# A change to a kernel

A Trainium2 kernel in raw Bass. Each change is traced through the code before it is run; then its result is given, and at the end why.

## The inputs

The reference program's inputs, by name, type and shape:

~~~text
x: float32 [64, 64, 512]
itok_B_0_6: int32 [64]
L0_cond_W: float32 [512, 512]
L0_cond_A: float32 [8, 16, 512]
L0_cond_Bm: float32 [8, 512, 16]
L0_cond_scalings: float32 [8]
L0_ffn_Wsh_up: float32 [2, 512, 256]
L0_ffn_Wsh_down: float32 [2, 256, 512]
L0_ffn_Wrt_up: float32 [16, 512, 256]
L0_ffn_Wrt_down: float32 [16, 256, 512]
L0_ffn_W_router: float32 [512, 16]
~~~

## The kernel

This version passes the check below. Parts that the changes do not touch are left out, as marked.

~~~python
from contextlib import ExitStack
import concourse.bass as bass
from concourse import mybir
F32 = mybir.dt.float32
BF16 = mybir.dt.bfloat16
F16 = mybir.dt.float16
I32 = mybir.dt.int32
U32 = mybir.dt.uint32
ALU = mybir.AluOpType
ACT = mybir.ActivationFunctionType
AX_X = mybir.AxisListType.X
RMAX = bass.bass_isa.ReduceOp.max
P = 128
B, S, H = 64, 64, 512
TOK = B * S
HK = H // P
# ... lines 17 to 22 stand in the diff
assert AR == P
CHUNK = 256
NT = CHUNK // P
NB = CHUNK // S
NC = TOK // CHUNK
TT = TOK // P
EM = E_SH * DM
# ... lines 30 to 32 left out
NJ = (TOK * K_TOP + E_RT * (P - 1)) // P
NJ_2 = NJ // 2
NJ_ALL = NJ + 1
assert NJ % 2 == 1
GRP = 8
NG = TT // GRP * K_TOP
WU, WD = HK * D, DM * H
UP_HI, UP_LO, DN_HI, DN_LO = 0, WU, 2 * WU, 2 * WU + WD
# ... lines 41 to 43 left out
SCALED = LIN_W, LIN_A, SH_UP, SH_DN, RT_UP, RT_DN, C_EARLY, C_ALL = range(8)
SH_FIRST, SH_REST, ROUTED = range(3)
EXP_ONE = 1 << 23
TOP = 14
BIAS = 127
HEAD = 2 * (TOP + 1) + H.bit_length() - 1 - (TOP + 1)
assert EARLY == NC - EARLY - 4 and EARLY <= A_HALF and NC % 4 == 0 and NC == E_RT and EM == HK and NG == 8
def adaln_moe_kernel(nc, xT, x_rows, idx, WT, AT, BmT, scal, sh_up, sh_dn, rt_w, w_r, out):
    ctx = ExitStack()
    with ctx:
        def sb(name, shape, dt=F32):
            return ctx.enter_context(nc.sbuf_tensor(name, shape, dt))
        def sem(name):
            return ctx.enter_context(nc.semaphore(name))
        def sems(name, n=2):
            return [sem(f"{name}{s}") for s in range(n)]
# ... lines 60 to 68 left out
        w_in = arrived(w_place).rearrange("p (k h) -> p k h", k=HK)
# ... lines 70 to 75 left out
        hid = [sb(f"hid{s}", [P, HK, CHUNK]) for s in range(2)]
# ... lines 77 to 86 left out
        def carve(sizes):
            at, views = 0, []
            for shape, dt in sizes:
                n = 1
                for d in shape:
                    n *= d
                words = n * (4 if dt is F32 else 2) // 4
                v = region[:, at:at + words]
                at += words
                if dt is not F32:
                    v = v.bitcast(dt)
                if len(shape) == 2:
                    v = v.rearrange("p (a b) -> p a b", a=shape[0])
                if len(shape) == 3:
                    v = v.rearrange("p (a b c) -> p a b c", a=shape[0], b=shape[1])
# ... lines 102 to 108 stand in the diff
        assert (2 * GRP * P + 3 * GRP * NJ_ALL) // 2 <= HK * H
        routed_bufs = carve([((H,), F32), ((2, HK, P), F16), ((H,), F32)] * 2)
        xg, xgT, rrow = routed_bufs[0::3], routed_bufs[1::3], routed_bufs[2::3]
        late = rtw[:].rearrange("p e n -> p (e n)").bitcast(F32)
        assert (NC + 4 * K_TOP) * NT * H + (2 * HK + EM) * CHUNK <= E_RT * WE // 2
        def sum_rows(c, n=1):
            return late[:, bass.ds(c * NT * H, n * NT * H)].rearrange("p (t h) -> p t h", h=H)
        def routed_row(slot, r, t):
            at = ((NC + slot * K_TOP + r) * NT + t) * H
            return late[:, at:at + H]
        ident = sb("ident", [P, P])
        lower = sb("lower", [P, P], BF16)
        ones = sb("ones", [P, P], BF16)
        iota_p = xam[1][:].bitcast(F16).rearrange("p (l n) -> p l n", n=GRP // 2)
        iota_e = sb("iota_e", [P, E_RT])
        tok_no = sb("tok_no", [P, TT], F16)
        part_i = sb("part_i", [P, 1], I32)
        part_f = sb("part_f", [P, 1])
        ad_i = sb("ad_i", [P, 1], I32)
        ad_f = sb("ad_f", [P, 1])
        sc_col = sb("sc_col", [P, 1])
        warm = sb("warm", [P, 1])
# ... lines 131 to 137 stand in the diff
        zsum = sb("zsum", [P, TT])
        gate = sb("gate", [P, K_TOP, TT])
        chosen = sb("chosen", [P, K_TOP, TT])
        words = TT * E_RT // 2
        oh = [arena[:, r * words:(r + 1) * words].bitcast(BF16).rearrange("p (t e) -> p t e", t=TT) for r in range(K_TOP + 1)]
        oh_sum = oh.pop()
        at = (K_TOP + 1) * words
        hi_i, lo_i = [arena[:, at + n * K_TOP * TT:at + (n + 1) * K_TOP * TT].bitcast(I32)
                      .rearrange("p (r t) -> p r t", r=K_TOP) for n in range(2)]
        at += 2 * K_TOP * TT
        hi_f, lo_f = [arena[:, at + n * K_TOP * TT // 2:at + (n + 1) * K_TOP * TT // 2].bitcast(F16)
# ... lines 149 to 167 left out
        unscale = sb("unscale", [P, len(SCALED)], I32)
        un_up, to_mid, un_dn = sb("un_up", [P, 3]), sb("to_mid", [P, 3]), sb("un_dn", [P, 3])
        x_max = [sb(f"x_max{s}", [P, 1]) for s in range(2)]
        x_max_all = [sb(f"x_max_all{s}", [P, 1]) for s in range(2)]
        x_expo = [sb(f"x_expo{s}", [P, 1], I32) for s in range(2)]
        x_unscale = [sb(f"x_unscale{s}", [P, 1], I32) for s in range(2)]
        x_scale = [sb(f"x_scale{s}", [P, 1], I32) for s in range(2)]
        un_cond = [sb(f"un_cond{s}", [P, 1]) for s in range(2)]
        w_to_a = sb("w_to_a", [P, 1])
        def col(v, n):
            return v[:, n:n + 1]
# ... lines 179 to 184 stand in the diff
        w_adapters, w_mask, w_cond, w_shared = sem("w_adapters"), sem("w_mask"), sem("w_cond"), sem("w_shared")
        w_loaded = sems("w_loaded", E_RT)
        lot_max_ready, lot_sum_ready, largest_ready, reduced, scale_ready, un_ready = (
            sem("lot_max_ready"), sem("lot_sum_ready"), sem("largest_ready"), sem("reduced"), sem("scale_ready"), sem("un_ready"))
        w_half, w_split, c_chunk_ready = sem("w_half"), sem("w_split"), sem("c_chunk_ready")
        ahead_loaded = sem("ahead_loaded")
        condT_loaded, condT_half, actT_ready = sems("condT_loaded"), sem("condT_half"), sem("actT_ready")
        hid_half, hid_ready = sem("hid_half"), sem("hid_ready")
        xgT_half, midT_half = sem("xgT_half"), sem("midT_half")
        iotas, masks, consts = sem("iotas"), sem("masks"), sem("consts")
        sort_iotas, val_found = sem("sort_iotas"), sem("val_found")
# ... lines 196 to 201 stand in the diff
        xa_ready, xam_ready = sem("xa_ready"), sem("xam_ready")
        cond_ready, rows_ready = sem("cond_ready"), sem("rows_ready")
# ... lines 204 to 209 stand in the diff
        tile_col_ready, tile_row_ready = sem("tile_col_ready"), sem("tile_row_ready")
        place_ready, place_used, sorted_ready = sem("place_ready"), sem("place_used"), sem("sorted_ready")
        up_ready, gelu_ready = sem("up_ready"), sem("gelu_ready")
        down_ready, shared_ready = sem("down_ready"), sem("shared_ready")
        x_loaded, x_last_loaded = sem("x_loaded"), sem("x_last_loaded")
        idx_first, idx_ready = sem("idx_first"), sem("idx_ready")
        xg_loaded = sems("xg_loaded")
        xgT_psum, xgT_ready = sem("xgT_psum"), sem("xgT_ready")
        r_up_ready, r_gelu_ready = sem("r_up_ready"), sem("r_gelu_ready")
        midT_psum, midT_ready = sem("midT_psum"), sem("midT_ready")
        r_dn_ready, rrow_ready = sem("r_dn_ready"), sem("rrow_ready")
        rrow_stored = sems("rrow_stored")
        y_loaded, e_loaded, c_r_loaded = sems("y_loaded"), sems("e_loaded"), sems("c_r_loaded", 4)
        half_weighed, weighed, e_half_weighed, e_weighed = (
            sem("half_weighed"), sem("weighed"), sem("e_half_weighed"), sem("e_weighed"))
        out_stored, e_stored = sem("out_stored"), sem("e_stored")
# ... lines 226 to 238 left out
        def late_condT(s, c=None):
# ... lines 240 to 242 left out
            at = (NC + 4 * K_TOP + s) * NT * H
            return late[:, at:at + HK * CHUNK]
        def late_tmp(s):
            at = (NC + 4 * K_TOP + 2) * NT * H
            return late[:, at:at + EM * CHUNK] if s else tmp[:]
        def by_block(v):
            return v.rearrange("p (k t) -> p k t", k=HK)
        def shared_w(u):
            at, n = ((UP_HI, UP_LO), (DN_HI, DN_LO))[u], (WU, WD)[u]
            return (lambda a: shw[:, :, at[a]:at[a] + n], (arrived(0), spare)[u].rearrange("p (e n) -> p e n", e=E_SH),
                    (SH_UP, SH_DN)[u])
        @block.sync
        def _(sp):
            sp.dma_start(at_in, AT).then_inc(w_adapters, 16)
# ... lines 257 to 263 stand in the diff
            sp.dma_start(spare, sh_dn).then_inc(w_shared, 16)
            sp.wait_ge(act_used, 1)
# ... lines 266 to 274 left out
            def store_cond(c, s):
                sp.wait_ge(rows_ready, NT * c + NT)
                sp.dma_start(chunk_rows(xc_dram, c), rows[s][:]).then_inc(rows_stored[s], 16)
                sp.wait_ge(condT_ready, NT * c + NT)
                sp.dma_start(chunk_T(xcT_dram, c), flat(hid[s][:])).then_inc(condT_stored[s], 16)
# ... lines 280 to 390 left out
            for s in range(2):
                sp.wait_ge(c_r_loaded[2 + s], K_TOP * NT * 16 * (EARLY // 2 + 1))
# ... lines 393 to 400 left out
        def _(pool):
# ... lines 402 to 406 left out
            nc.gpsimd.memset(ident[:], 0.0).then_inc(masks, 1)
# ... lines 408 to 410 left out
            nc.gpsimd.affine_select(out=ident[:], in_=ident[:], compare_op=ALU.not_equal, fill=1.0, base=0,
                                    pattern=[[-1, P]], channel_multiplier=1).then_inc(consts, 1)
            nc.gpsimd.affine_select(out=lower[:], in_=lower[:], compare_op=ALU.is_gt, fill=0.0, base=0,
                                    pattern=[[1, P]], channel_multiplier=-1).then_inc(consts, 1)
# ... lines 415 to 431 stand in the diff
            nc.gpsimd.iota(iota_p, [[1, P], [0, GRP // 2]], base=0, channel_multiplier=0,
                           allow_small_or_imprecise_dtypes=True).then_inc(sort_iotas, 1)
# ... lines 434 to 436 left out
            def gather(i, s, first):
# ... lines 438 to 441 left out
                nc.gpsimd.tensor_copy(slot_idx[s][:], tok[:, bass.ds(j, 1)]).then_inc(copied, 1)
# ... lines 443 to 479 left out
        def _(act):
            def high(dst, src, n):
                nc.scalar.activation(dst, src, ACT.Copy, scale=col(scale, n).bitcast(F32)).then_inc(w_half, 1)
            def high_shared(u):
                part, place, n = shared_w(u)
                nc.scalar.activation(part(0), place, ACT.Copy, scale=col(scale, n).bitcast(F32)).then_inc(w_half, 1)
# ... lines 486 to 490 left out
            def high_condT(c, s, n=C_ALL, early=False, place=None):
# ... lines 492 to 497 left out
                else:
                    act.wait_ge(up_ready, EM * c - EM)
                src, by = place or (early_condT(c) if early else late_condT(s, c)), col(scale, n).bitcast(F32)
                nc.scalar.activation(actT[s][:, 0], by_block(src), ACT.Copy, scale=by).then_inc(condT_half, 1)
            def lot_sums(e):
# ... lines 503 to 507 left out
                for u in range(2):
                    place = rtw[:, 0, u * WU:(u + 1) * WU] if e > 5 else shw[:, u, DN_LO:DN_LO + WD]
                    last = nc.scalar.activation(place, arrived(e + 1)[:, u * WU:(u + 1) * WU], ACT.Abs,
                                                accum_out=lot_max[:, u, e:e + 1])
                last.then_inc(lot_sum_ready, 1)
            def high_linear(dst, src, n):
                nc.scalar.activation(dst, src, ACT.Copy, scale=col(scale, n).bitcast(F32)).then_inc(lin_half, 1)
            def high_x(c, s):
                act.wait_ge(x_scale_ready, c - 1)
                act.wait_ge(act_used, c - 1)
                nc.scalar.activation(xp[s][:, 0], act_in[s][:], ACT.Copy, scale=x_scale[s][:].bitcast(F32)).then_inc(x_half, 1)
            def cond_rows(i, s, first=False):
                c = 2 * i + s
# ... lines 521 to 526 stand in the diff
                        ins = nc.scalar.copy(rows[s][:, t, :], COND[NT * s + t][:])
                    else:
                        ins = nc.scalar.activation(rows[s][:, t, :], COND[NT * s + t][:], ACT.Copy, scale=un_cond[s][:])
                    ins.then_inc(rows_ready, 1)
            def cond_T(c, i, s, first=False):
                if not first:
                    act.wait_ge(condT_stored[s], 16 * i)
                for t in range(NT):
# ... lines 535 to 543 stand in the diff
            high_linear(at_[:, 0], at_in, LIN_A)
            cond_rows(0, 0, first=True)
            high_x(2, 0)
            cond_step(0, 1, first=True)
            high_x(3, 1)
            cond_T(1, 0, 1, first=True)
# ... lines 550 to 560 stand in the diff
                    high_x(2 * i + s + 1, 1 - s)
                    cond_T(2 * i + s - 1, i - 1 + s, 1 - s)
                    if i == 2:
                        lot_sums(5 + 2 * s)
# ... lines 565 to 570 stand in the diff
                if more:
                    high_x(c + 1, 1 - s)
                else:
                    high_condT(0, 0, C_EARLY, early=True)
                    nc.scalar.activation(warm[:], sc_col[:], ACT.Gelu)
# ... lines 576 to 587 stand in the diff
                for s in range(2):
                    routed_step(i, s)
            for s in range(2):
                routed_step(A_HALF - 1, s, more=s == 0)
            def gelus(c, s, n=SH_REST, early=False, blocks=range(EM)):
                if early and c == 0:
                    act.wait_ge(actT_ready, 1)
                else:
                    act.wait_ge(hid_ready, c if early else c - 1)
                place = tmp[:] if early else late_tmp(s)
                for em in blocks:
                    act.wait_ge(up_ready, EM * c + em + 1)
                    nc.scalar.activation(place[:, em * CHUNK:(em + 1) * CHUNK], UP[em % 2][:, 0:CHUNK], ACT.Gelu,
                                         scale=col(un_up, n)).then_inc(gelu_ready, 1)
            def high_hid(c, s, n=SH_REST, early=False):
                place = tmp[:] if early else late_tmp(s)
                if early and c < 2:
# ... lines 605 to 607 left out
                act.wait_ge(gelu_ready, EM * c + EM)
                nc.scalar.activation(hidT[s][:, 0], by_block(place), ACT.Copy, scale=col(to_mid, n)).then_inc(hid_half, 1)
            act.wait_ge(un_ready, 1)
# ... lines 611 to 617 stand in the diff
            gelus(1, 1, SH_FIRST, early=True, blocks=range(1, EM))
            high_hid(1, 1, SH_FIRST, early=True)
            high_condT(3, 1, C_EARLY, early=True)
            act.wait_ge(shifted_ready, 1)
            nc.scalar.activation(lg[:], lg[:], ACT.Exp)
            nc.scalar.activation(best[:, :, 1:2], best[:, :, 1:2], ACT.Exp).then_inc(exp_ready, 1)
            nc.scalar.activation(warm[:], sc_col[:], ACT.Gelu)
            for c in range(2, EARLY):
                gelus(c, c % 2, SH_FIRST, early=True)
                high_hid(c, c % 2, SH_FIRST, early=True)
# ... lines 628 to 630 left out
            def r_gelu(j, s):
                act.wait_ge(r_up_ready, j + 1)
                nc.scalar.activation(mid[s], R_UP[s][:, 0:D], ACT.Gelu, scale=col(un_up, ROUTED)).then_inc(r_gelu_ready, 1)
            def r_high(j, s):
                act.wait_ge(xgT_psum, j + 1)
                nc.scalar.activation(xgT[s][:, 0], R_XT[s][:].rearrange("p (k t) -> p k t", k=HK), ACT.Copy,
                                     scale=col(scale, C_ALL).bitcast(F32)).then_inc(xgT_half, 1)
            def r_rows(j, i, s, first=False):
# ... lines 639 to 641 left out
                nc.scalar.activation(rrow[s], R_DN[s][:], ACT.Copy, scale=col(un_dn, ROUTED)).then_inc(rrow_ready, 1)
# ... lines 643 to 674 left out
        def _(dve):
# ... lines 676 to 679 left out
                dve.wait_ge(v_step, steps[0])
            dve.wait_ge(w_mask, 2 * 16)
            dve.wait_ge(iotas, 3)
# ... lines 683 to 688 stand in the diff
                nc.vector.tensor_tensor(
                    xam[s][:].rearrange("p (b t) -> p b t", b=NB), XA[:, 0:CHUNK].rearrange("p (b t) -> p b t", b=NB),
# ... lines 691 to 709 stand in the diff
                                        apply_absolute_value=True).then_inc(c_chunk_ready, 1)
            def lot_maxima(at):
                e = 4 * at[0] + at[1]
                dve.wait_ge(w_loaded[e], 16)
                nc.vector.tensor_reduce(lot_max[:, :, bass.ds(e, 1)].rearrange("p u a -> p (u a)"),
                                        arrived(e + 1).rearrange("p (u n) -> p u n", u=2), AX_X, ALU.max,
                                        apply_absolute_value=True).then_inc(lot_max_ready, 1)
            def scales(n, a, b):
                dve.wait_ge(reduced, n)
                link(nc.vector.tensor_scalar(expo[:, a:b], largest_all[:, a:b].bitcast(I32), 255 * EXP_ONE, None, ALU.bitwise_and))
                link(nc.vector.tensor_scalar(neg_expo[:, a:b], expo[:, a:b], float(30 * EXP_ONE), -1.0, ALU.max, ALU.mult))
                link(nc.vector.tensor_scalar(unscale[:, a:b], neg_expo[:, a:b], -1.0, float(-TOP * EXP_ONE), ALU.mult, ALU.add))
                nc.vector.tensor_scalar(scale[:, a:b], neg_expo[:, a:b], float((TOP + 2 * BIAS) * EXP_ONE), None,
                                        ALU.add).then_inc(scale_ready, 1)
            def result_scales(n, c, up, dn):
# ... lines 725 to 727 left out
                nc.vector.scalar_tensor_tensor(col(un_dn, n), col(un_up, n), float(1 << HEAD), col(unscale, dn).bitcast(F32),
                                               ALU.mult, ALU.mult).then_inc(un_ready, 1)
            def low(dst, src, n, hi, half):
                dve.wait_ge(w_half, half)
                nc.vector.scalar_tensor_tensor(dst, src, col(scale, n).bitcast(F32), hi, ALU.mult, ALU.subtract).then_inc(w_split, 1)
            def low_routed(e):
                def part(at):
                    return rtw[:, bass.ds(e, 1), at:at + WU].rearrange("p a n -> p (a n)")
                low(part(UP_LO), arrived(e + 1)[:, 0:WU], RT_UP, part(UP_HI), 2 * e + 3)
                low(part(DN_LO), arrived(e + 1)[:, WU:], RT_DN, part(DN_HI), 2 * e + 4)
            def x_largest(i, s):
                dve.wait_ge(act_loaded[s], 16 * (i + 1))
                nc.vector.tensor_reduce(x_max[s][:], flat(act_in[s][:]), AX_X, ALU.max, apply_absolute_value=True).then_inc(x_max_found, 1)
# ... lines 741 to 757 stand in the diff
                part, place, n = shared_w(u)
                if u:
                    dve.wait_ge(lot_sum_ready, 3)
                low(part(1), place, n, part(0), u + 1)
            def search_step(i, s, lots, masked=False):
                c = 2 * i + s
                if not masked:
                    mask_xa(c, s)
                row_max(c - 1, 1 - s)
                x_low(c + 1, 1 - s)
# ... lines 768 to 779 stand in the diff
            mask_xa(0, 0)
            dve.wait_ge(w_cond, 3 * 16)
            dve.wait_ge(w_adapters, 16)
            nc.vector.tensor_reduce(col(largest, LIN_W), arrived(w_place), AX_X, ALU.max, apply_absolute_value=True)
            nc.vector.tensor_reduce(col(largest, LIN_A), arrived(a_place)[:, 0:HK * AR], AX_X, ALU.max,
                                    apply_absolute_value=True).then_inc(largest_ready, 1)
            scales(1, LIN_W, SH_UP)
            dve.wait_ge(w_shared, 2 * 16)
            nc.vector.tensor_reduce(col(largest, SH_UP), arrived(0), AX_X, ALU.max, apply_absolute_value=True)
            nc.vector.tensor_reduce(col(largest, SH_DN), spare, AX_X, ALU.max,
                                    apply_absolute_value=True).then_inc(largest_ready, 1)
            mask_xa(1, 1)
            low_linear(wt[:, 1], w_in, LIN_W, wt[:, 0], 1)
            low_linear(at_[:, 1], at_in, LIN_A, at_[:, 0], 2)
            dve.wait_ge(scale_ready, 1)
# ... lines 795 to 801 stand in the diff
            search_step(1, 1, [(1, 0)])
            for i in range(2, A_HALF // 2):
# ... lines 804 to 810 left out
            nc.vector.tensor_reduce(largest[:, RT_UP:RT_DN + 1], lot_max[:], AX_X, ALU.max)
            nc.vector.tensor_reduce(col(largest, C_EARLY), c_chunk[:, 0:EARLY], AX_X, ALU.max).then_inc(largest_ready, 1)
            scales(3, RT_UP, C_ALL)
            result_scales(SH_FIRST, C_EARLY, SH_UP, SH_DN)
            def low_condT(c, s, place=None, n=C_ALL):
                dve.wait_ge(condT_half, c + 1)
                nc.vector.scalar_tensor_tensor(actT[s][:, 1], by_block(place or late_condT(s, c)), col(scale, n).bitcast(F32),
                                               actT[s][:, 0], ALU.mult, ALU.subtract).then_inc(actT_ready, 1)
            def low_early(c):
                low_condT(c, c % 2, early_condT(c), C_EARLY if c < EARLY else C_ALL)
            def low_early_hid(c):
                dve.wait_ge(hid_half, c + 1)
                nc.vector.scalar_tensor_tensor(hidT[c % 2][:, 1], by_block(tmp[:]), col(to_mid, SH_FIRST),
                                               hidT[c % 2][:, 0], ALU.mult, ALU.subtract).then_inc(hid_ready, 1)
            def add_x(c, tiles=range(NT)):
# ... lines 826 to 832 left out
                for t in tiles:
                    dve.wait_ge(down_ready, NT * c + t + 1)
                    nc.vector.scalar_tensor_tensor(rows[s][:, t, :], DOWN[t][:], col(un_dn, SH_FIRST), x_in[:, t, :],
                                                   ALU.mult, ALU.add).then_inc(shared_ready, 1)
            def low_step(i, s, more=True):
# ... lines 838 to 841 left out
                    x_low(c + 1, 1 - s)
                if more:
# ... lines 844 to 860 stand in the diff
            for r in range(K_TOP):
                link(nc.vector.tensor_tensor(oh[r][:], iota_e[:].unsqueeze(1).to_broadcast([P, TT, E_RT]),
                                             chosen[:, r, :].unsqueeze(2).to_broadcast([P, TT, E_RT]), ALU.is_equal))
            nc.vector.tensor_tensor(oh_sum[:], oh[0][:], oh[1][:], ALU.add).then_inc(onehot_ready, 1)
# ... lines 865 to 867 left out
            src, dst, d = acc0, acc1, 1
            while d < TT:
                nc.vector.tensor_copy(dst[:, 0:d, :], src[:, 0:d, :])
                link(nc.vector.tensor_tensor(dst[:, d:, :], src[:, d:, :], src[:, :TT - d, :], ALU.add))
                if d == 2:
                    link(nc.vector.tensor_tensor(lg[:], lg[:], best[:, :, 0:1].to_broadcast([P, TT, E_RT]), ALU.subtract))
                    nc.vector.tensor_tensor(best[:, :, 1:2], best[:, :, 1:2], best[:, :, 0:1], ALU.subtract).then_inc(shifted_ready, 1)
# ... lines 875 to 877 left out
                src, dst, d = dst, src, 2 * d
# ... lines 879 to 905 left out
            nc.vector.tensor_scalar(tile_col[:], tile_col[:], float(E_RT - 1), None, ALU.min).then_inc(tile_col_ready, 1)
            dve.wait_ge(sort_iotas, 2)
            def places(g):
                i, s = g // 2, g % 2
                at = slice(i * GRP, (i + 1) * GRP)
# ... lines 911 to 920 left out
                nc.vector.tensor_tensor(in_val[s], in_val[s], tok_no[:, at].unsqueeze(1).to_broadcast([P, NJ_ALL, GRP]),
                                        ALU.mult).then_inc(place_ready, 1)
# ... lines 923 to 942 left out
            nc.vector.tensor_scalar(tok[:], INV[:, 0:NJ_ALL], float(TOK // 2), None, ALU.add).then_inc(sorted_ready, 1)
# ... lines 944 to 949 left out
            def low_xgT(j, s):
                dve.wait_ge(xgT_half, j + 1)
                nc.vector.scalar_tensor_tensor(xgT[s][:, 1], R_XT[s][:].rearrange("p (k t) -> p k t", k=HK),
                                               col(scale, C_ALL).bitcast(F32), xgT[s][:, 0], ALU.mult, ALU.subtract).then_inc(xgT_ready, 1)
            def split_midT(j, s):
                dve.wait_ge(midT_psum, j + 1)
                src = R_MT[s][:, 0:D].rearrange("p (m t) -> p m t", m=DM)
                nc.vector.tensor_scalar(midT[s][:, 0], src, col(to_mid, ROUTED), None, ALU.mult).then_inc(midT_half, 1)
                dve.wait_ge(midT_half, j + 1)
                nc.vector.scalar_tensor_tensor(midT[s][:, 1], src, col(to_mid, ROUTED), midT[s][:, 0],
                                               ALU.mult, ALU.subtract).then_inc(midT_ready, 1)
# ... lines 961 to 978 left out
            def low_hid(c, s):
                dve.wait_ge(hid_half, c + 1)
                nc.vector.scalar_tensor_tensor(hidT[s][:, 1], by_block(late_tmp(s)), col(to_mid, SH_REST),
                                               hidT[s][:, 0], ALU.mult, ALU.subtract).then_inc(hid_ready, 1)
            def add_routed(c, r, slot, signal):
                for t in range(NT):
                    y = sum_rows(c)[:, t, :]
                    last = nc.vector.scalar_tensor_tensor(y, routed_row(slot, r, t), gate[:, r, bass.ds(c * NT + t, 1)], y,
                                                          ALU.mult, ALU.add)
                last.then_inc(signal, 1)
            def weigh(c, slot, m, n, half, done):
                dve.wait_ge(c_r_loaded[slot], K_TOP * NT * 16 * m)
# ... lines 991 to 998 left out
            def add_shared(c, first=False):
# ... lines 1000 to 1003 left out
                for t in range(NT):
                    dve.wait_ge(down_ready, NT * c + t + 1)
                    y = sum_rows(c)[:, t, :]
                    nc.vector.scalar_tensor_tensor(y, DOWN[t][:], col(un_dn, SH_REST), y, ALU.mult, ALU.add).then_inc(shared_ready, 1)
# ... lines 1008 to 1032 left out
        def _(pe):
            mm = nc.tensor.matmul
            PASSES = ((0, 0), (0, 1), (1, 0))
            def adapter_inputs(c, i, s, first=False, whole=False):
# ... lines 1037 to 1042 left out
                for k in range(HK):
                    for n, (ap, bp) in enumerate(PASSES[0:1] if whole else PASSES):
                        last = mm(XA[:, 0:CHUNK], at_in[:, k, :] if whole else at_[:, ap, k, :],
                                  act_in[s][:, k, :] if whole else xp[s][:, bp, k, :],
                                  start=(k == 0 and n == 0), stop=(k == HK - 1 and (whole or n == 2)))
                last.then_inc(xa_ready, 1)
            def cond_products(c, s, t, whole=False):
                if not whole:
                    pe.wait_ge(rows_ready, NT * c - 2 * NT + t + 1)
                at = slice(t * P, (t + 1) * P)
                for k in range(HK):
                    for n, (ap, bp) in enumerate(PASSES[0:1] if whole else PASSES):
                        last = mm(COND[NT * s + t][:], act_in[s][:, k, at] if whole else xp[s][:, ap, k, at],
                                  w_in[:, k, :] if whole else wt[:, bp, k, :], start=(k == 0 and n == 0), stop=False)
                if t == NT - 1:
                    last.then_inc(act_used, 1)
            def adapter_products(c, s):
                pe.wait_ge(xam_ready, c + 1)
# ... lines 1061 to 1066 stand in the diff
                        pe.wait_ge(condT_ready, NT * c - NT + t + 1)
                    for k in range(HK):
                        last = nc.tensor.transpose(XPOSE[t][:, k * P:(k + 1) * P], rows[s][:, t, k * P:(k + 1) * P], ident[:])
                    last.then_inc(xpose_ready, 1)
# ... lines 1071 to 1084 stand in the diff
                router_products(c - 1, 1 - s, first)
                adapter_products(c, s)
            pe.wait_ge(w_adapters, 16)
            pe.wait_ge(consts, 2)
            adapter_inputs(0, 0, 0, first=True, whole=True)
            pe.wait_ge(w_cond, 3 * 16)
            for t in range(NT):
# ... lines 1092 to 1097 stand in the diff
                cond_step(2 * i + 1, i, 1)
            def prefix_products():
                pe.wait_ge(onehot_ready, 1)
                mm(PRE[:], lower[:], oh_sum[:].rearrange("p t e -> p (t e)"), start=True, stop=True)
                mm(TOT[:], ones[:], oh_sum[:].rearrange("p t e -> p (t e)"), start=True, stop=True).then_inc(prefix_ready, 1)
            def tile_expert_product():
                pe.wait_ge(tile_col_ready, 1)
                mm(TILE_E[0:1, 0:NJ_ALL + 2], tile_col[:], ident[:, 0:NJ_ALL + 2], start=True, stop=True).then_inc(tile_row_ready, 1)
            def inversion_products(g):
                pe.wait_ge(place_ready, g + 1)
                for n in range(GRP):
                    last = mm(INV[:, 0:NJ_ALL], in_part[g % 2][:, :, n], in_val[g % 2][:, :, n],
                              start=(g == 0 and n == 0), stop=(g == NG - 1 and n == GRP - 1))
                last.then_inc(place_used, 1)
            def shared_up(i, s, first=False, blocks=range(EM)):
                c = 2 * i + s
                pe.wait_ge(actT_ready, c + 1)
                for em in blocks:
                    e, m = em // DM, em % DM
                    if not (first and em < 2):
                        pe.wait_ge(gelu_ready, EM * c + em - 1)
                    for k in range(HK):
                        for n, (wp, xp) in enumerate(PASSES):
                            w0 = (UP_HI, UP_LO)[wp] + k * D + m * P
                            last = mm(UP[em % 2][:, 0:CHUNK], shw[:, e, w0:w0 + P], actT[s][:, xp, k, :],
                                      start=(k == 0 and n == 0), stop=(k == HK - 1 and n == 2))
                    last.then_inc(up_ready, 1)
            def shared_down(i, s, first=False, tiles=range(NT)):
                c = 2 * i + s
                pe.wait_ge(hid_ready, c + 1)
                for t in tiles:
                    if not first:
                        pe.wait_ge(shared_ready, NT * c - NT + t + 1)
                    for em in range(EM):
                        for n, (xp, wp) in enumerate(PASSES):
                            w0 = (DN_HI, DN_LO)[wp] + em % DM * H
                            last = mm(DOWN[t][:], hidT[s][:, xp, em, t * P:(t + 1) * P], shw[:, em // DM, w0:w0 + H],
                                      start=(em == 0 and n == 0), stop=(em == EM - 1 and n == 2))
# ... lines 1136 to 1146 stand in the diff
            shared_down(0, 0, first=True, tiles=range(1))
            shared_up(0, 1, blocks=range(3, EM))
            shared_down(0, 0, first=True, tiles=range(1, NT))
            for t in range(NT):
                shared_up(1, 0, blocks=range(2 * t, 2 * t + 2))
                shared_down(0, 1, tiles=range(t, t + 1))
            tile_expert_product()
            shared_up(1, 1, blocks=range(2))
# ... lines 1155 to 1167 left out
            def r_transpose_x(j, i, s, first=False):
# ... lines 1169 to 1171 left out
                for k in range(HK):
                    last = nc.tensor.transpose(R_XT[s][:, k * P:(k + 1) * P], xg[s][:, k * P:(k + 1) * P], ident[:])
                last.then_inc(xgT_psum, 1)
# ... lines 1175 to 1178 left out
            def r_up(j, s, e, first=False):
# ... lines 1180 to 1182 left out
                for k in range(HK):
                    for n, (xp, wp) in enumerate(PASSES):
                        w0 = (UP_HI, UP_LO)[wp] + k * D
                        last = mm(R_UP[s][:, 0:D], xgT[s][:, xp, k, :], rtw[:, bass.ds(e, 1), w0:w0 + D].rearrange("p a d -> p (a d)"),
                                  start=(k == 0 and n == 0), stop=(k == HK - 1 and n == 2))
                last.then_inc(r_up_ready, 1)
            def r_transpose_mid(j, s, first=False):
# ... lines 1190 to 1192 left out
                for m in range(DM):
                    last = nc.tensor.transpose(R_MT[s][:, m * P:(m + 1) * P], mid[s][:, m * P:(m + 1) * P], ident[:])
                last.then_inc(midT_psum, 1)
            def r_down(j, s, e, first=False):
# ... lines 1197 to 1199 left out
                for m in range(DM):
                    for n, (xp, wp) in enumerate(PASSES):
                        w0 = (DN_HI, DN_LO)[wp] + m * H
                        last = mm(R_DN[s][:], midT[s][:, xp, m, :], rtw[:, bass.ds(e, 1), w0:w0 + H].rearrange("p a h -> p (a h)"),
                                  start=(m == 0 and n == 0), stop=(m == DM - 1 and n == 2))
                last.then_inc(r_dn_ready, 1)
            pe.wait_ge(w_split, SPLITS)
            pe.wait_ge(sorted_ready, 1)
            pe.wait_ge(gelu_ready, EM * EARLY)
# ... lines 1209 to 1256 left out
def kernel(x, itok_B_0_6, L0_cond_W, L0_cond_A, L0_cond_Bm, L0_cond_scalings, L0_ffn_Wsh_up, L0_ffn_Wsh_down,
# ... lines 1258 to 1261 left out
    def blocks(w, e, k, n):
# ... lines 1263 to 1287 left out
~~~

## The check

Each version is built for the chip and then run in the instruction-level simulator with its race detector on. The run must end, and the outputs must be finite and agree with the reference within bounds. A version can fail by a data race, a semaphore race, a deadlock, NaN or inf, wrong values, a read of memory that it has not written, or a refusal by the build. The simulator fills memory that was never written with NaN and refuses most reads of bytes that still belong to an earlier tile.

## Change 1, to the kernel above

~~~diff
--- before.py
+++ after.py
@@ -17,6 +17,7 @@
 D = 256
 DM = D // P
 E_SH, E_RT = 2, 16
+SLOT = P // HK
 K_TOP = 2
 N_AD, RANK = 8, 16
 AR = N_AD * RANK
@@ -102,7 +103,7 @@
                 views.append(v)
             assert at <= HK * H + HK * AR + H + HK * E_RT
             return views
-        wt, at_, bmt, wr = carve([((2, HK, H), F16), ((2, HK, AR), F16), ((H,), F32), ((HK, E_RT), F32)])
+        wt, at_, bmt = carve([((2, HK, H), F16), ((2, HK, AR), F16), ((H,), F32)])
         acc0, acc1, pref = carve([((TT, E_RT), F32)] * 3)
         inv_bufs = carve([((P, GRP), F16), ((NJ_ALL, GRP), F16)] * 2 + [((NJ_ALL, GRP), F16)])
         in_part, in_val, iota_j = inv_bufs[0:4:2], inv_bufs[1:4:2], inv_bufs[4]
@@ -131,7 +132,9 @@
         idx_b = sb("idx_b", [P, B], I32)
         mask = sb("mask", [P, B])
         lg = sb("lg", [P, TT, E_RT])
-        lg_c = [sb(f"lg_c{s}", [P, NT, E_RT]) for s in range(2)]
+        wr = sb("wr", [P, HK, SLOT])
+        fold = sb("fold", [P, E_RT])
+        lg_parts = sb("lg_parts", [P, CHUNK])
         best_c = [sb(f"best_c{s}", [P, NT, 8]) for s in range(2)]
         best_i_c = [sb(f"best_i_c{s}", [P, NT, 8], U32) for s in range(2)]
         best = sb("best", [P, TT, K_TOP])
@@ -179,6 +182,7 @@
         slot_idx = [sb(f"slot_idx{s}", [P, 1], I32) for s in range(2)]
         bank = [ctx.enter_context(nc.psum_tensor(f"bank{i}", [P, 512], F32)) for i in range(8)]
         XA, COND, XPOSE, LOGIT = bank[0], bank[1:3] + bank[6:8], bank[3:5], bank[5]
+        PARTS = XPOSE[0][:, 0:CHUNK]
         PRE, TOT, INV, TILE_E = bank[6], bank[7], bank[0], bank[5]
         UP, DOWN = bank[1:3], bank[3:5]
         R_XT, R_UP, R_MT, R_DN = [bank[0], bank[5]], bank[6:8], bank[2:0:-1], bank[3:5]
@@ -196,6 +200,7 @@
         v_step = sem("v_step")
         lin_half, lin_split = sem("lin_half"), sem("lin_split")
         x_max_found, x_max_ready, x_reduced = sem("x_max_found"), sem("x_max_ready"), sem("x_reduced")
+        x_unscale_ready, un_cond_ready = sem("x_unscale_ready"), sem("un_cond_ready")
         x_expo_ready, x_scale_ready = sem("x_expo_ready"), sem("x_scale_ready")
         x_half, x_split = sem("x_half"), sem("x_split")
         act_loaded, act_used = sems("act_loaded"), sem("act_used")
@@ -204,6 +209,7 @@
         xpose_ready, condT_ready = sem("xpose_ready"), sem("condT_ready")
         rows_stored, condT_stored = sems("rows_stored"), sems("condT_stored")
         logit_ready, logit_copied, best_ready = sem("logit_ready"), sem("logit_copied"), sem("best_ready")
+        parts_ready, parts_copied, fold_ready = sem("parts_ready"), sem("parts_copied"), sem("fold_ready")
         place_found, top_ready = sem("place_found"), sem("top_ready")
         onehot_ready, prefix_ready = sem("onehot_ready"), sem("prefix_ready")
         shifted_ready, exp_ready = sem("shifted_ready"), sem("exp_ready")
@@ -257,7 +263,7 @@
             sp.dma_start(flat(act_in[0][:]), chunk_T(xT, 0)).then_inc(act_loaded[0], 16)
             sp.dma_start(sc_col[:], scal).then_inc(w_mask, 16)
             sp.dma_start(idx_b[:], idx.partition_broadcast(P)).then_inc(w_mask, 16)
-            for dst, src in ((w_in, WT), (bmt, BmT), (wr, w_r)):
+            for dst, src in ((w_in, WT), (bmt, BmT), (wr[:, :, 0:E_RT], w_r)):
                 sp.dma_start(dst, src).then_inc(w_cond, 16)
             sp.dma_start(flat(act_in[1][:]), chunk_T(xT, 1)).then_inc(act_loaded[1], 16)
             sp.dma_start(arrived(0), sh_up).then_inc(w_shared, 16)
@@ -415,17 +421,41 @@
             def reduce_max(n, a, b):
                 pool.wait_ge(largest_ready, n)
                 nc.gpsimd.partition_all_reduce(largest_all[:, a:b], largest[:, a:b], P, RMAX).then_inc(reduced, 1)
-            def x_reduce(c, s):
+            def x_scales(c, s):
                 pool.wait_ge(x_max_ready, c - 1)
                 nc.gpsimd.partition_all_reduce(x_max_all[s][:], x_max[s][:], P, RMAX).then_inc(x_reduced, 1)
+                pool.wait_ge(x_reduced, c - 1)
+                nc.gpsimd.tensor_scalar(x_expo[s][:], x_max_all[s][:].bitcast(I32), float(30 * EXP_ONE), None, ALU.max).then_inc(x_expo_ready, 1)
+                pool.wait_ge(x_expo_ready, c - 1)
+                nc.gpsimd.tensor_scalar(x_unscale[s][:], x_expo[s][:], float(-TOP * EXP_ONE), None, ALU.add).then_inc(x_unscale_ready, 1)
+                nc.gpsimd.tensor_scalar(x_scale[s][:], x_expo[s][:], -1.0, float((TOP + 2 * BIAS) * EXP_ONE),
+                                        ALU.mult, ALU.add).then_inc(x_scale_ready, 1)
+            def result_scale(c, s):
+                pool.wait_ge(x_unscale_ready, c - 1)
+                pool.wait_ge(rows_ready, NT * c - NT)
+                nc.gpsimd.tensor_tensor(un_cond[s][:], x_unscale[s][:].bitcast(F32), col(unscale, LIN_W).bitcast(F32),
+                                        ALU.mult).then_inc(un_cond_ready, 1)
+            def best_places(c, s):
+                pool.wait_ge(place_found, c * NT + NT)
+                nc.gpsimd.tensor_copy(best[:, c * NT:(c + 1) * NT, :], best_c[s][:, :, 0:K_TOP])
+                nc.gpsimd.tensor_copy(chosen[:, :, c * NT:(c + 1) * NT],
+                                      best_i_c[s][:, :, 0:K_TOP].rearrange("p t r -> p r t")).then_inc(top_ready, 1)
             reduce_max(1, LIN_W, SH_UP)
             reduce_max(2, SH_UP, RT_UP)
             pool.wait_ge(scale_ready, 1)
-            for c in range(2, NC):
-                x_reduce(c, c % 2)
-                if c == NC // 2 + 1:
+            x_scales(2, 0)
+            for c in range(1, NC):
+                if c + 1 < NC:
+                    result_scale(c + 1, 1 - c % 2)
+                if c + 2 < NC:
+                    x_scales(c + 2, c % 2)
+                if c + 1 == NC // 2:
                     reduce_max(3, RT_UP, C_ALL)
+                if c > 1:
+                    best_places(c - 2, c % 2)
             reduce_max(4, C_ALL, C_ALL + 1)
+            for s in range(2):
+                best_places(NC - 2 + s, s)
             pool.wait_ge(onehot_ready, 1)
             nc.gpsimd.iota(iota_j, [[1, NJ_ALL], [0, GRP]], base=0, channel_multiplier=0,
                            allow_small_or_imprecise_dtypes=True).then_inc(sort_iotas, 1)
@@ -521,6 +551,7 @@
                 if not first:
                     act.wait_ge(rows_stored[s], 16 * i)
                     act.wait_ge(c_chunk_ready, c - 1)
+                    act.wait_ge(un_cond_ready, c - 1)
                 for t in range(NT):
                     act.wait_ge(cond_ready, NT * c + t + 1)
                     if first:
@@ -535,9 +566,15 @@
                     act.wait_ge(xpose_ready, NT * c + t + 1)
                     nc.scalar.copy(hid[s][:, :, t * P:(t + 1) * P],
                                    XPOSE[t][:].rearrange("p (k t) -> p k t", k=HK)).then_inc(condT_ready, 1)
+            def parts(c):
+                act.wait_ge(parts_ready, c + 1)
+                if not (isinstance(c, int) and c == 0):
+                    act.wait_ge(logit_ready, c)
+                nc.scalar.copy(lg_parts[:], PARTS).then_inc(parts_copied, 1)
             def cond_step(i, s, first=False):
                 c = 2 * i + s
                 cond_T(c - 1, i - 1 + s, 1 - s, first)
+                parts(c - 1)
                 cond_rows(i, s, first and s)
             act.wait_ge(scale_ready, 1)
             high_linear(wt[:, 0], w_in, LIN_W)
@@ -550,11 +587,13 @@
             lot_sums(1)
             act.wait_ge(scale_ready, 2)
             high_shared(0)
+            parts(1)
             cond_rows(1, 0)
             high_x(4, 0)
             cond_T(2, 1, 0)
             lot_sums(3)
             high_shared(1)
+            parts(2)
             cond_rows(1, 1)
             for i in range(2, A_HALF // 2):
                 for s in range(2):
@@ -565,6 +604,7 @@
                     else:
                         for e in (9 + 4 * s, 11 + 4 * s):
                             lot_sums(e)
+                    parts(2 * i + s - 1)
                     cond_rows(i, s)
             def routed_step(i, s, more=True):
                 c = 2 * i + s
@@ -576,12 +616,14 @@
                 cond_T(c - 1, i - 1 + s, 1 - s)
                 for e in range(2):
                     high_routed(2 * c - NC + e)
+                parts(c - 1)
                 cond_rows(i, s)
             high_x(NC // 2 + 1, 1)
             cond_T(NC // 2 - 1, A_HALF // 2 - 1, 1)
             act.wait_ge(scale_ready, 3)
             for e in range(2):
                 high_routed(e)
+            parts(NC // 2 - 1)
             cond_rows(A_HALF // 2, 0)
             routed_step(A_HALF // 2, 1)
             with act.Fori(A_HALF // 2 + 1, A_HALF - 1) as i:
@@ -611,7 +653,9 @@
             gelus(0, 0, SH_FIRST, early=True, blocks=range(1))
             cond_T(NC - 1, A_HALF - 1, 1)
             high_condT(1, 1, C_EARLY, early=True)
-            gelus(0, 0, SH_FIRST, early=True, blocks=range(1, EM))
+            gelus(0, 0, SH_FIRST, early=True, blocks=range(1, 2))
+            parts(NC - 1)
+            gelus(0, 0, SH_FIRST, early=True, blocks=range(2, EM))
             high_hid(0, 0, SH_FIRST, early=True)
             gelus(1, 1, SH_FIRST, early=True, blocks=range(1))
             high_condT(2, 0, C_EARLY, early=True)
@@ -683,6 +727,9 @@
             link(nc.vector.tensor_scalar(ad_i[:], part_i[:], RANK.bit_length() - 1, None, ALU.logical_shift_right))
             link(nc.vector.tensor_copy(ad_f[:], ad_i[:]))
             link(nc.vector.tensor_copy(part_f[:], part_i[:]))
+            dve.wait_ge(consts, 1)
+            nc.vector.tensor_reduce(fold[:], ident[:].rearrange("p (k e) -> p e k", e=SLOT)[:, 0:E_RT, :], AX_X, ALU.add).then_inc(fold_ready, 1)
+            nc.vector.memset(wr[:, :, E_RT:], 0.0).then_inc(logit_copied, 1)
             link(nc.vector.tensor_scalar(mask[:], idx_b[:], ad_f[:], sc_col[:], ALU.is_equal, ALU.mult))
             def mask_xa(c, s):
                 dve.wait_ge(xa_ready, c + 1)
@@ -691,19 +738,17 @@
                     mask[:, bass.ds(c * NB, NB)].unsqueeze(2).to_broadcast([P, NB, S]), ALU.mult,
                 ).then_inc(xam_ready, 1)
             def top(c, s):
+                at = c * NT
                 dve.wait_ge(logit_ready, c + 1)
-                nc.vector.tensor_copy(lg_c[s][:], LOGIT[:, 0:NT * E_RT].rearrange("p (t e) -> p t e", t=NT)).then_inc(logit_copied, 1)
-                dve.wait_ge(logit_copied, c + 1)
-                nc.vector.tensor_copy(lg[:, bass.ds(c * NT, NT), :], lg_c[s][:])
+                nc.vector.tensor_copy(lg[:, at:at + NT, :], LOGIT[:, 0:NT * E_RT].rearrange("p (t e) -> p t e", t=NT)).then_inc(logit_copied, 1)
+                dve.wait_ge(logit_copied, c + 2)
+                if c > 1:
+                    dve.wait_ge(top_ready, c - 1)
                 for t in range(NT):
-                    nc.vector.max(best_c[s][:, t, :], lg_c[s][:, t, :]).then_inc(best_ready, 1)
+                    nc.vector.max(best_c[s][:, t, :], lg[:, at + t, :]).then_inc(best_ready, 1)
                 dve.wait_ge(best_ready, c * NT + NT)
-                nc.vector.tensor_copy(best[:, bass.ds(c * NT, NT), :], best_c[s][:, :, 0:K_TOP])
                 for t in range(NT):
-                    nc.vector.max_index(best_i_c[s][:, t, :], best_c[s][:, t, :], lg_c[s][:, t, :]).then_inc(place_found, 1)
-                dve.wait_ge(place_found, c * NT + NT)
-                nc.vector.tensor_copy(chosen[:, :, bass.ds(c * NT, NT)],
-                                      best_i_c[s][:, :, 0:K_TOP].rearrange("p t r -> p r t")).then_inc(top_ready, 1)
+                    nc.vector.max_index(best_i_c[s][:, t, :], best_c[s][:, t, :], lg[:, at + t, :]).then_inc(place_found, 1)
             def row_max(c, s):
                 dve.wait_ge(rows_ready, NT * c + NT)
                 nc.vector.tensor_reduce(c_chunk[:, bass.ds(c, 1)], rows[s][:].rearrange("p t h -> p (t h)"), AX_X, ALU.max,
@@ -741,17 +786,8 @@
                 dve.wait_ge(x_max_found, 2 * i + s - 1)
                 nc.vector.tensor_scalar(x_max[s][:].bitcast(I32), x_max[s][:].bitcast(I32), 255 * EXP_ONE, None,
                                         ALU.bitwise_and).then_inc(x_max_ready, 1)
-            def x_scales(c, s):
-                dve.wait_ge(x_reduced, c - 1)
-                nc.vector.tensor_scalar(x_expo[s][:], x_max_all[s][:].bitcast(I32), float(30 * EXP_ONE), None,
-                                        ALU.max).then_inc(x_expo_ready, 1)
-                dve.wait_ge(x_expo_ready, c - 1)
-                nc.vector.tensor_scalar(x_unscale[s][:], x_expo[s][:], float(-TOP * EXP_ONE), None, ALU.add)
-                nc.vector.tensor_scalar(x_scale[s][:], x_expo[s][:], -1.0, float((TOP + 2 * BIAS) * EXP_ONE),
-                                        ALU.mult, ALU.add).then_inc(x_scale_ready, 1)
             def x_low(c, s):
                 dve.wait_ge(x_half, c - 1)
-                nc.vector.tensor_tensor(un_cond[s][:], x_unscale[s][:].bitcast(F32), col(unscale, LIN_W).bitcast(F32), ALU.mult)
                 nc.vector.scalar_tensor_tensor(xp[s][:, 1], act_in[s][:], x_scale[s][:].bitcast(F32), xp[s][:, 0],
                                                ALU.mult, ALU.subtract).then_inc(x_split, 1)
             def low_shared(u):
@@ -768,12 +804,10 @@
                 if masked:
                     lot_maxima(lots[0])
                 x_largest(i + 1, s)
-                for at in lots[1:2] if masked else lots[0:1]:
+                for at in lots[1:] if masked else lots:
                     lot_maxima(at)
-                x_scales(c + 2, s)
-                for at in lots[2:] if masked else lots[1:]:
-                    lot_maxima(at)
-                top(c - 1, 1 - s)
+                if c > 1:
+                    top(c - 2, s)
             def low_linear(dst, src, n, hi, half):
                 dve.wait_ge(lin_half, half)
                 nc.vector.scalar_tensor_tensor(dst, src, col(scale, n).bitcast(F32), hi, ALU.mult, ALU.subtract).then_inc(lin_split, 1)
@@ -795,7 +829,6 @@
             link(nc.vector.tensor_tensor(w_to_a[:], col(scale, LIN_W).bitcast(F32), col(unscale, LIN_A).bitcast(F32), ALU.mult))
             link(nc.vector.tensor_scalar(mask[:], mask[:], w_to_a[:], None, ALU.mult))
             x_largest(1, 0)
-            x_scales(2, 0)
             search_step(0, 1, [(0, 0)], masked=True)
             scales(2, SH_UP, RT_UP)
             search_step(1, 0, [(0, 2)])
@@ -844,17 +877,16 @@
                     x_largest(i + 1, s)
                 if c + 1 == NC:
                     low_early(0)
-                low_routed(2 * c - NC)
-                if more:
-                    x_scales(c + 2, s)
-                low_routed(2 * c - NC + 1)
-                top(c - 1, 1 - s)
+                for e in range(2):
+                    low_routed(2 * c - NC + e)
+                top(c - 2, s)
             for i in range(A_HALF // 2, A_HALF):
                 for s in range(2):
                     low_step(i, s, more=i < A_HALF - 1)
             row_max(NC - 1, 1)
             dve.wait_ge(c_chunk_ready, NC)
             nc.vector.tensor_reduce(col(largest, C_ALL), c_chunk[:], AX_X, ALU.max).then_inc(largest_ready, 1)
+            top(NC - 2, 0)
             low_early(1)
             top(NC - 1, 1)
             dve.wait_ge(top_ready, NC)
@@ -1061,6 +1093,8 @@
                 for t in range(NT):
                     mm(COND[NT * s + t][:], xam[s][:, t * P:(t + 1) * P], bmt, start=False, stop=True).then_inc(cond_ready, 1)
             def cond_transposes(c, s, first=False):
+                if not first:
+                    pe.wait_ge(parts_copied, c)
                 for t in range(NT):
                     pe.wait_ge(rows_ready, NT * c + t + 1)
                     if not first:
@@ -1071,14 +1105,20 @@
             def router_products(c, s, first=False):
                 pe.wait_ge(condT_ready, NT * c + NT)
                 if not first:
-                    pe.wait_ge(logit_copied, c)
+                    pe.wait_ge(parts_copied, c)
+                for k in range(HK):
+                    last = mm(PARTS[k * SLOT:(k + 1) * SLOT, :], wr[:, k, :], hid[s][:, k, :], start=True, stop=True)
+                last.then_inc(parts_ready, 1)
+            def router_sums(c):
+                pe.wait_ge(parts_copied, c + 1)
+                pe.wait_ge(logit_copied, c + 1)
                 for t in range(NT):
-                    for k in range(HK):
-                        last = mm(LOGIT[:, t * E_RT:(t + 1) * E_RT], hid[s][:, k, t * P:(t + 1) * P], wr[:, k, :],
-                                  start=(k == 0), stop=(k == HK - 1))
+                    last = mm(LOGIT[:, t * E_RT:(t + 1) * E_RT], lg_parts[:, t * P:(t + 1) * P], fold[:], start=True, stop=True)
                 last.then_inc(logit_ready, 1)
             def cond_step(c, i, s, first=False):
                 adapter_inputs(c, i, s, whole=first)
+                if not first:
+                    router_sums(c - 2)
                 cond_products(c, s, 0, whole=first)
                 cond_transposes(c - 1, 1 - s, first)
                 cond_products(c, s, 1, whole=first)
@@ -1092,6 +1132,7 @@
                 cond_products(0, 0, t, whole=True)
             adapter_products(0, 0)
             cond_step(1, 0, 1, first=True)
+            pe.wait_ge(fold_ready, 1)
             pe.wait_ge(lin_split, 2)
             with pe.Fori(1, A_HALF) as i:
                 cond_step(2 * i, i, 0)
@@ -1136,11 +1177,13 @@
                     last.then_inc(down_ready, 1)
             pe.wait_ge(w_split, 2)
             pe.wait_ge(rows_ready, TT - NT)
+            router_sums(NC - 2)
             shared_up(0, 0, first=True, blocks=range(1))
             cond_transposes(NC - 1, 1)
             shared_up(0, 0, first=True, blocks=range(1, 3))
             router_products(NC - 1, 1)
             shared_up(0, 0, first=True, blocks=range(3, EM))
+            router_sums(NC - 1)
             shared_up(0, 1, blocks=range(1))
             prefix_products()
             shared_up(0, 1, blocks=range(1, 3))
~~~

### Trace

1. The diff in order.
- Constants: `SLOT = P // HK` = 32.
- `carve` loses `wr`. New tensors are `wr` [P,4,32], `fold` [P,16] and `lg_parts` [P,256]; `lg_c` goes.
- `PARTS` is bank 3, columns 0:256 (`XPOSE[0]`).
- New semaphores: `x_unscale_ready`, `un_cond_ready`, `parts_ready`, `parts_copied`, `fold_ready`.
- SP: the `w_r` load goes to `wr[:, :, 0:E_RT]`.
- Pool: `x_scales`, `result_scale` and `best_places` replace `x_reduce`.
- ACT: a wait on `un_cond_ready`; `parts(c)` copies `PARTS` to `lg_parts`.
- DVE: `fold` reduction, `wr` memset (first `logit_copied` increment), `top` on `lg` delayed by one step, `x_scales` and `un_cond` removed.
- PE: `router_products` writes 32-partition strips, `router_sums` adds them, `cond_transposes` waits `parts_copied`.

2. Arithmetic. For each k, stationary `wr[:, k, :]` is [128,32] and moving `hid[s][:, k, :]` is [128,256], giving 32 partitions from 0, 32, 64 and 96. The Trainium skill's TensorE page allows column tiles at those start partitions. Each matmul has start and stop and owns one quadrant, so no partial sum can be cleared. `fold[p,e]` sums `ident[p, 32k+e]` over k, which is 1 exactly when p % 32 == e. `router_sums` therefore gives token-by-expert sums over the four k, the old layout [128 tokens, 16] at `t * E_RT`. The second start at t=1 clears bits only, and nothing accumulates on t=0.

3. Are partitions 16 to 31 of every strip defined? They come from `wr[:, :, E_RT:]`, zeroed by the DVE memset. The first PE read is `router_products(0)`, after `adapter_products(0, 0)` waits `xam_ready` 1, which `mask_xa(0, 0)` raises later on the strict-FIFO DVE. The loaded half is covered by `pe.wait_ge(w_cond, 3 * 16)`. Memset and DMA touch disjoint columns. `fold` waits `consts` 1: the `ident` select is the first of two increments on Pool, and a core cannot finish its share of the second before the first. PE waits `fold_ready` before its Fori, where `router_sums(0)` first runs. Closed.

4. Bank 3. Does `router_products(c)` overwrite transposes not yet copied? `pe.wait_ge(condT_ready, NT * c + NT)` covers both tiles. Do the next transposes overwrite strips? In step c, `cond_transposes(c-1)` waits `parts_copied` c-1, so parts 0..c-2 are out; product c-2 was issued in step c-1. At the end `DOWN[0]` is also bank 3: `shared_down(0, 0)` follows `router_sums(NC - 1)`, which waits `parts_copied` 16. Closed by those waits.

5. `lg_parts` and `LOGIT`. `parts(c)` waits `logit_ready` c, so sum c-1 has read `lg_parts`. `router_sums(c)` waits `logit_copied` c+1: the memset is count 1 and `top(c-1)` makes c+1. `top(c)` itself waits c+2, its own copy. The off-by-one is consistent.

6. Is there a cycle in the steady state? PE step c runs adapter inputs, sum c-2, products, transposes c-1, `router_products(c-1)`, adapter products c. ACT step c runs `high_x(c+1)`, `cond_T(c-1)`, `parts(c-1)`, `cond_rows(c)`. `parts(c-1)` needs `logit_ready` c-1, from sum c-2 earlier in the same PE step. First trip: PE step 1 has no sum; ACT `parts(0)` skips the logit wait and needs `parts_ready` 1, raised before `adapter_products(1)`. Middle trip c=7: sum 5 needs `parts_copied` 6 (ACT step 6) and `logit_copied` 6 (`top(4)`, DVE step 6). These are all earlier work.

7. Pool scale chain. `x_scales(2)` precedes the loop; iteration c makes `result_scale(c+1)` and `x_scales(c+2)`. `high_x(c+1)` needs `x_scale_ready` c, from iteration c-1, fed by `x_largest` in DVE step c-1. `cond_rows(c)` needs `un_cond_ready` c-1, which is `result_scale(c)` in iteration c-1; that waits `rows_ready` NT*c-NT, so `cond_rows(c-2)` is done with the slot. `unscale` for LIN_W is complete before `scale_ready` 1, which Pool awaits.

8. Removed DVE waits on `x_reduced`: can `x_largest` for c+2 overwrite `x_max[s]` while Pool still reduces chunk c? DVE step c-1 ran `x_low(c)`, which waited `x_half` c-1; ACT raised that after `x_scale_ready` c-1, itself after the reduction. Can Pool overwrite `x_scale[s]` too early? `x_scales(c+2)` waits `x_max_ready` c+1, raised by DVE in step c after `x_low(c)`; ACT's read precedes `x_half`. `x_unscale[s]` is read by `result_scale(c)` in the Pool iteration before the overwrite, and `x_scales(c+2)` waits on `x_reduced`, raised by a later Pool instruction, before it overwrites. Closed.

9. Pool operands are all SBUF. The integer values are multiples of 2^23, exact in fp32, and the largest stored result is at most 238·2^23, below 2^31. `best_places` copies fp32 and casts small indices. The all-reduce crosses cores, and `pool.wait_ge(x_reduced, c - 1)` stands before its reader, as the GPSIMD page of the Trainium skill requires. Other reads stay within a partition.

10. `top(c)` reuses `best_c[s]` and `best_i_c[s]`; it waits `top_ready` c-1, so places 0..c-2 are copied. `best_places(c-2)` in iteration c matches `top(c-2)` in DVE step c. At c=7 Pool reaches `reduce_max(3, ...)` after `x_scales(9)`; DVE raises `largest_ready` 3 after `top(5)`, which needs `top_ready` 4 from Pool iteration 5. No cycle.

11. Tail. PE `router_sums(14)` needs `parts_copied` 15 (ACT step 15) and `logit_copied` 15 (`top(13)`, DVE step 15). ACT then does gelu block 0, `cond_T(15)`, `high_condT(1)`, gelu block 1, `parts(15)`. PE does blocks 1 and 2 (block 2 needs `gelu_ready` 1), then `router_products(15)`; block 3 needs `gelu_ready` 2, raised before `parts(15)`. `router_sums(15)` needs `logit_copied` 16 from `top(14)`, which DVE runs before `low_early(1)`. `top(14)` needs `top_ready` 13, from Pool iteration 14. Pool's `reduce_max(4, ...)` is fed before `top(14)`. `top(15)` needs `top_ready` 14, from iteration 15. `prefix_products` follows the final `top_ready` NC. The tail runs through.

12. Space: `wr` 512, `fold` 64 and `lg_parts` 1024 bytes per partition, less 256 for `lg_c`, is +1344. The full total needs left-out lines and cannot be formed.

13. Weighing: no fault found. The riskiest new access is the strip write into bank 3, shared with `XPOSE[0]` and `DOWN[0]`; it closes by `pe.wait_ge(condT_ready, NT * c + NT)`, `pe.wait_ge(parts_copied, c)` and `router_sums`' wait on `parts_copied`. Residual risk lies in the unseen space total and left-out lines. The forecast is a pass.

Verdict before the run: it passes the check (chance of passing: 83 in 100).

### Result

The version passed the check. It also gave the right result on a Trainium2 chip.

## Why change 1 passed

A near version failed with a data race:

~~~text
PsumBankConflict: PSUM bank conflict (core 0): DVE READ(bank5) and the earlier PE WRITE(bank5) both use PSUM bank 5, partitions 0-31, and nothing orders them: the earlier instruction is PE instruction #87 and engine DVE is only synchronized with PE instructions through #54.
Prior Instruction I-2710 :  PE Matmult wait:S[parts_copied]>=R[PE_tmp_2636] out=[dt.float32@bank5_set+256:[[512, 32], [1, 256]]] in=[dt.float32@hid1_set:[[1024, 128], [1, 256]], dt.float32@wr_set:[[128, 128], [1, 32]]] start_tensor_calc=True stop_tensor_calc=True tile_size=(128, 32) tile_position=(0, 0) 
[cut]
~~~

From that version to this one:

~~~diff
--- before.py
+++ after.py
@@ -183,5 +183,5 @@
         bank = [ctx.enter_context(nc.psum_tensor(f"bank{i}", [P, 512], F32)) for i in range(8)]
         XA, COND, XPOSE, LOGIT = bank[0], bank[1:3] + bank[6:8], bank[3:5], bank[5]
-        PARTS = LOGIT[:, CHUNK:2 * CHUNK]
+        PARTS = XPOSE[0][:, 0:CHUNK]
         PRE, TOT, INV, TILE_E = bank[6], bank[7], bank[0], bank[5]
         UP, DOWN = bank[1:3], bank[3:5]
@@ -431,5 +431,7 @@
                 nc.gpsimd.tensor_scalar(x_scale[s][:], x_expo[s][:], -1.0, float((TOP + 2 * BIAS) * EXP_ONE),
                                         ALU.mult, ALU.add).then_inc(x_scale_ready, 1)
+            def result_scale(c, s):
                 pool.wait_ge(x_unscale_ready, c - 1)
+                pool.wait_ge(rows_ready, NT * c - NT)
                 nc.gpsimd.tensor_tensor(un_cond[s][:], x_unscale[s][:].bitcast(F32), col(unscale, LIN_W).bitcast(F32),
                                         ALU.mult).then_inc(un_cond_ready, 1)
@@ -444,4 +446,6 @@
             x_scales(2, 0)
             for c in range(1, NC):
+                if c + 1 < NC:
+                    result_scale(c + 1, 1 - c % 2)
                 if c + 2 < NC:
                     x_scales(c + 2, c % 2)
@@ -1090,4 +1094,6 @@
                     mm(COND[NT * s + t][:], xam[s][:, t * P:(t + 1) * P], bmt, start=False, stop=True).then_inc(cond_ready, 1)
             def cond_transposes(c, s, first=False):
+                if not first:
+                    pe.wait_ge(parts_copied, c)
                 for t in range(NT):
                     pe.wait_ge(rows_ready, NT * c + t + 1)
~~~

The change could most easily have broken where the strips of partial logits live. They occupy half a bank, and a bank is shared whole: the Trainium skill's PSUM page forbids two engines on one bank and quadrant at once, even at disjoint columns.

The near version put them in the upper half of `LOGIT`, bank 5. `top` reads bank 5 on DVE, while PE's `router_products` waits only `condT_ready` and `parts_copied`, neither of which follows that read. The message shows exactly this: a PE Matmult waiting on `parts_copied`, writing bank 5 from column 256, against a DVE read of bank 5.

This version has `PARTS = XPOSE[0][:, 0:CHUNK]`, bank 3. There, in the search steps, the other engine is ACT alone: `cond_T` reads the transposes and `parts` reads the strips. `router_products` waits `condT_ready` at NT*c+NT, so both transposes are copied out; the new `pe.wait_ge(parts_copied, c)` in `cond_transposes` holds the next transposes until the earlier strips are out. Bank 5 is left with `router_sums`, whose wait `logit_copied` c+1 follows the copy of chunk c-1, and `top(c)` waits `logit_ready` c+1. Later `DOWN[0]` reuses bank 3 after `router_sums(NC - 1)` has waited `parts_copied` NC.

The trace in hindsight. The forecast was right. Step 4 decided it by ordering the strips in bank 3 against the transposes and `DOWN[0]`; step 5 closed bank 5, where the near version raced, though it argued by counts and did not name the bank-wide conflict. Step 9 gives one false bound: 238·2^23 is the largest `x_scale` only, while `x_expo`, whose source is masked with `255 * EXP_ONE`, can hold up to 255·2^23. That is still below 2^31, so the conclusion of step 9 stands. The pass settles the space doubt of step 12, which rested on left-out lines, and the chip's right result agrees with the simulator.

To carry over. When partial results move into part of a PSUM bank, list every engine that touches any column of that bank in the same quadrants, and check that a wait orders each pair, disjoint columns included.
